# A change to a kernel

A Trainium2 kernel in Tile for eight cores. Each change is traced through the code before it is run; then its result is given, and at the end why.

## The inputs

From the reference program:

~~~python
kernel_name = 'mk_flamingo_gated_d1_seqx_r8_0d9f3b'
~~~

The reference program's inputs, by name, type and shape, before any split over the cores:

~~~text
x: bfloat16 [16, 64, 256]
ctx_2048: bfloat16 [16, 64, 256]
g_xattn: bfloat16 [1]
g_ffn: bfloat16 [1]
L0_xattn_wq: bfloat16 [256, 2048]
L0_xattn_wk: bfloat16 [256, 512]
L0_xattn_wv: bfloat16 [256, 512]
L0_xattn_wo: bfloat16 [2048, 256]
L0_xattn_wk_ctx: bfloat16 [256, 512]
L0_xattn_wv_ctx: bfloat16 [256, 512]
L0_xattn_q_norm_w: bfloat16 [128]
L0_xattn_k_norm_w: bfloat16 [128]
L0_ffn_gate_w: bfloat16 [256, 768]
L0_ffn_up_w: bfloat16 [256, 768]
L0_ffn_down_w: bfloat16 [768, 256]
L0_ffn_gate_scale: bfloat16 [768]
L0_ffn_up_scale: bfloat16 [768]
L0_ffn_down_scale: bfloat16 [256]
~~~

## The kernel

This version passes the check below.

~~~python
import ml_dtypes
import numpy as np
from concourse import bass, mybir
from concourse.libnrt import (
    PhysicalAddress,
    get_dma_mask_from_physical,
    logical_to_physical_core_id,
)
_ALL = ("core_a", "core_b", "hbm")
BF = mybir.dt.bfloat16
F32 = mybir.dt.float32
U16 = mybir.dt.uint16
ACTF = mybir.ActivationFunctionType
OP = mybir.AluOpType
AX = mybir.AxisListType
ET = mybir.EngineType
ORDER = """
bn D
ag D
ve D
xce D
rs G
cTt P
cTc A
dgx D
kwc D
xTt P
kpC P
xTc A
kpS P
we D
ksqC A
kevS A
ckt D
kstC P
wa D
qp0 P
kseC A
ksqS A
kpwC G
krS D
qc0 A
kstS P
qp1 P
kseS A
qsq0 D
kpwS G
bcC P
cq D
qc1 A
qst0 P
rtS P
qse0 D
bceC A
qsq1 D
qpw0 G
bcS P
ruS A
ktcC D
qst1 P
rsS P
tg A
qse1 A
bceS A
ws G
qr1 D
swC P
rvS A
vp1 P
ktcS D
kspC A
kspS D
qp2 P
qr0 D
gs A
qpw1 G
qk1 P
qc2 A
wfo D
qp3 P
vc1 A
mx1 D
qsq2 G
vp0 P
qc3 A
nb1 D
qr2 D
qk0 P
ex12 A
qr3 G
ex10 A
qsq3 D
qst2 P
ex13 A
mx0 D
qst3 P
ex11 A
qse3 A
qse2 A
nb0 D
warm 1
pt1 P
vc0 D
ex00 A
qk2 P
ex02 A
ptc1 D
qpw2 G
ex03 A
xad P
mx2 D
pv1 P
ex01 A
ss1 P
aoe1 A
qpw3 G
rc1 D
pt0 P
nb2 D
bp1 P
ex21 A
ptc0 D
qk3 P
ex23 A
rbc1 D
ex20 A
pv0 P
ex22 A
mx3 D
ss0 P
ao1 G
aoe0 A
pt2 P
rc0 D
nb3 D
bp0 P
ptc2 D
ex32 A
rbc0 D
ex30 A
ss2 P
wo1 P
ex33 A
rc2 D
rc30 D
pt30 P
ao0 D
bp30 P
ex31 A
bp2 P
ptc30 D
rbc30 D
pv2 P
rbc2 A
pv30 P
rc31 D
pt31 P
wo0 P
ao30 D
ptc31 A
ao2 D
bp31 P
wo30 P
rbc31 A
pv31 P
wo2 P
ao31 D
wo31 P
"""
PN = ()
def input_shard_spec():
    return {
        "x": (_ALL, None, None),
        "ctx_2048": (_ALL, None, None),
        "L0_ffn_gate_w": (_ALL, None),
        "L0_ffn_up_w": (_ALL, None),
        "L0_ffn_down_w": (_ALL, None),
    }
def _consts():
    hd, L = 128, 64
    inv = 1.0 / 10000.0 ** (np.arange(0, hd, 2, dtype=np.float32) / hd)
    fr = np.outer(np.arange(L, dtype=np.float32), inv)
    emb = np.concatenate([fr, fr], -1)
    cos, sin = np.cos(emb), np.sin(emb)
    sgn = np.where(np.arange(hd) < 64, 1.0, -1.0)
    ident = np.eye(128)
    swap = np.roll(ident, 64, axis=0)
    rows = np.arange(128)[:, None] % 64
    mask = np.where(np.arange(64)[None, :] > rows, -1e30, 0.0)
    out = np.concatenate([ident, swap, mask, cos.T, (sin * sgn).T], 1)
    return out.astype(ml_dtypes.bfloat16)
def kernel(tc, ins, outs):
    nc = tc.nc
    out = outs[0]
    x = ins["x"].rearrange("b l d -> (b l) d")
    ctx = ins["ctx_2048"].rearrange("b l d -> (b l) d")
    cst_d = nc.inline_tensor(_consts(), name="cst_tab")
    with (
        tc.sbuf_pool(name="sb", bufs=1) as sb,
        tc.sbuf_pool(name="wk", bufs=4) as wk,
        tc.tile_pool(name="dr", bufs=1, space=bass.MemoryType.DRAM) as dr,
        tc.psum_pool(name="psb", bufs=2) as psb,
        tc.psum_pool(name="pss", bufs=2) as pss,
        tc.psum_pool(name="pst", bufs=2) as pst,
        tc.psum_pool(name="pso", bufs=1) as pso,
        tc.psum_pool(name="psa", bufs=1) as psa,
        tc.manual_schedule(engines={ET.PE, ET.Activation, ET.DVE, ET.Pool, ET.SP}),
    ):
        def T(shape, dt=BF, name=None):
            return sb.tile(shape, dt, name=name)
        x_sb = T([128, 256], name="x_sb")
        nc.sync.dma_start(out=x_sb[:], in_=x)
        c_sb = T([128, 256], name="c_sb")
        nc.scalar.dma_start(out=c_sb[:], in_=ctx)
        cst = T([128, 448], name="cst")
        nc.sync.dma_start(out=cst[:, 0:128], in_=cst_d[:, 0:128])
        ident = cst[:, 0:128]
        swap = cst[:, 128:256]
        mask = cst[:, 256:320]
        cossinT = cst[:, 320:448]
        scr = T([128, 512], name="scr")
        nc.vector.memset(scr[:], 0.0)
        dmy = T([128, 1], F32, name="dmy")
        nc.scalar.activation(dmy[:], scr[:, 0:1], ACTF.Exp)
        def wload(name, key, c0, width):
            t = T([128, 2, width], name=name)
            nc.sync.dma_start(
                out=t[:],
                in_=ins[key].rearrange("(p k) n -> p k n", k=2)[:, :, c0 : c0 + width],
            )
            return t
        w_kc = wload("w_kc", "L0_xattn_wk_ctx", 0, 512)
        w_k = wload("w_k", "L0_xattn_wk", 0, 512)
        wf = T([96, 3, 256], name="wf")
        for m, key in enumerate(("L0_ffn_gate_w", "L0_ffn_up_w", "L0_ffn_down_w")):
            nc.sync.dma_start(
                out=wf[:, m, :],
                in_=ins[key].rearrange("r c -> (r c)").rearrange("(p c) -> p c", p=96),
            )
        nc.sync.dma_start(out=cst[:, 128:448], in_=cst_d[:, 128:448])
        w_q = [None] * 4
        w_q[0] = wload("w_q0", "L0_xattn_wq", 0, 512)
        w_q[1] = wload("w_q1", "L0_xattn_wq", 512, 512)
        w_vc = wload("w_vc", "L0_xattn_wv_ctx", 0, 512)
        w_v = wload("w_v", "L0_xattn_wv", 0, 512)
        gg = T([128, 2], name="gg")
        for i, key in enumerate(("g_xattn", "g_ffn")):
            nc.sync.dma_start(
                out=gg[:, i : i + 1], in_=ins[key][None, :].to_broadcast([128, 1])
            )
        for i in range(2, 4):
            w_q[i] = wload(f"w_q{i}", "L0_xattn_wq", 512 * i, 512)
        fsc = T([96, 3, 256], name="fsc")
        for m, key in enumerate(("L0_ffn_gate_scale", "L0_ffn_up_scale")):
            nc.sync.dma_start(
                out=fsc[:, m, :],
                in_=ins[key].rearrange("(q c) -> q c", q=3)[None, :, :].to_broadcast([32, 3, 256]),
            )
        nc.sync.dma_start(
            out=fsc[:, 2, :], in_=ins["L0_ffn_down_scale"][None, :].to_broadcast([96, 256])
        )
        w_o = T([128, 16, 256], name="w_o")
        wo_src = ins["L0_xattn_wo"].rearrange("(h d) n -> d h n", d=128)
        for i in range(4):
            nc.sync.dma_start(
                out=w_o[:, 4 * i : 4 * i + 4, :], in_=wo_src[:, 4 * i : 4 * i + 4, :]
            )
        qkw = T([128, 2], name="qkw")
        for i, key in enumerate(("L0_xattn_k_norm_w", "L0_xattn_q_norm_w")):
            nc.gpsimd.dma_start(out=qkw[:, i : i + 1], in_=ins[key][:, None])
        mhalf = T([128, 8], F32, name="mhalf")
        nc.gpsimd.memset(mhalf[:], -0.5)
        ones = T([128, 1], name="ones")
        nc.gpsimd.memset(ones[:], 1.0)
        gath = T([128, 8, 256], name="gath")
        gw = T([128, 2, 768], name="gw")
        uw = T([128, 2, 768], name="uw")
        dw = T([128, 6, 256], name="dw")
        wd = dr.tile([3, 24576], BF, name="wd")
        accb = psa.tile([128, 512], F32, name="accb", tag="acc")
        acc = accb[:, 0:256]
        def mm(o, l, r, start, stop):
            nc.tensor.matmul(o, l, r, start=start, stop=stop, skip_group_check=True)
        def warm(n, start=False):
            for _ in range(n):
                mm(accb[:, 288:512], scr[:, 0:128], scr[:, 0:224], start, True)
        warm(14, True)
        V = {}
        def per_partition(e, o, i, s):
            if e == "A":
                nc.scalar.activation(o, i, ACTF.Copy, scale=s)
            else:
                nc.vector.tensor_scalar_mul(o, i, s)
        def DG(e):
            return nc.vector if e == "D" else nc.gpsimd
        def copy(e, o, i):
            (nc.scalar.copy if e == "A" else nc.vector.tensor_copy)(o, i)
        def ps_t(shape, dt=BF):
            return pst.tile(shape, dt, name="tps", tag="t")
        def norm_stats(src, p):
            def bn():
                V[p + "st"] = T([128, 6], F32, name=p + "st")
                nc.vector.bn_stats(V[p + "st"][:], src())
            def ag():
                V[p + "mv"] = T([128, 2], F32, name=p + "mv")
                nc.vector.bn_aggr(V[p + "mv"][:], V[p + "st"][:])
            def ve():
                V[p + "ve"] = T([128, 1], F32, name=p + "ve")
                nc.vector.tensor_scalar_add(V[p + "ve"][:], V[p + "mv"][:, 1:2], 1e-5)
            def rs():
                V[p + "rs"] = T([128, 1], F32, name=p + "rs")
                nc.gpsimd.tensor_tensor(
                    V[p + "rs"][:], V[p + "ve"][:], mhalf[:, 0:1], op=OP.pow
                )
            def xce(e="D"):
                V[p + "xc"] = T([128, 256], name=p + "xc")
                DG(e).tensor_scalar(
                    V[p + "xc"][:], src(), scalar1=V[p + "mv"][:, 0:1], scalar2=None,
                    op0=OP.subtract,
                )
            def dgx(e="D"):
                V[p + "dg"] = T([128, 128], name=p + "dg")
                per_partition(e, V[p + "dg"][:], ident, V[p + "rs"][:])
            return bn, ag, ve, rs, xce, dgx
        def cols2(t, k):
            return t[:].rearrange("t (p k) -> t k p", k=2)[:, k, :]
        bn, ag, ve, rs, xce, dgx = norm_stats(lambda: x_sb[:], "l1")
        cT = T([128, 2, 128], name="cT")
        xT = T([128, 2, 128], name="xT")
        def cTt():
            V["cTp"] = ps_t([128, 2, 128])
            for k in range(2):
                nc.tensor.transpose(V["cTp"][:, k, :], cols2(c_sb, k), ident)
        def xTt():
            V["xTp"] = ps_t([128, 2, 128], F32)
            for k in range(2):
                mm(V["xTp"][:, k, :], cols2(V["l1xc"], k), V["l1dg"][:], True, True)
        qkwf = T([128, 2], F32, name="qkwf")
        ktab = T([128, 2, 64], name="ktab")
        qtab = T([128, 2, 64], name="qtab")
        def kwc():
            nc.vector.tensor_scalar_mul(qkwf[:, 0:1], qkw[:, 0:1], float(np.sqrt(128.0)))
        def ckt(e):
            per_partition(e, ktab[:].rearrange("p a b -> p (a b)"), cossinT, qkwf[:, 0:1])
        def cq(e):
            copy(e, qkwf[:, 1:2], qkw[:, 1:2])
            per_partition(e, qtab[:].rearrange("p a b -> p (a b)"), cossinT, qkwf[:, 1:2])
        wfv = wf[:].rearrange("p m c -> p (m c)")
        eb = T([96, 768], U16, name="eb")
        mg = T([96, 768], name="mg")
        big = T([96, 768], F32, name="bigm")
        wr0 = T([96, 768], name="wr0")
        wr = T([96, 3, 256], name="wr")
        tg = T([128, 2], F32, name="tg")
        def we():
            nc.vector.tensor_scalar(
                eb[:], wfv.bitcast(U16), scalar1=0x7F80, scalar2=None, op0=OP.bitwise_and
            )
            nc.vector.tensor_scalar(
                mg[:], eb[:].bitcast(BF), scalar1=2.0**-6, scalar2=1.5 * 2.0**20,
                op0=OP.max, op1=OP.mult,
            )
        def wa(e):
            DG(e).tensor_add(big[:], wfv, mg[:])
        def ws(e):
            DG(e).tensor_sub(wr0[:], big[:], mg[:])
        nident = T([96, 96], name="nident")
        def nid(e):
            nc.gpsimd.tensor_scalar_mul(nident[:], ident[0:96, 0:96], -1.0)
        def wr_(m0, m1):
            n = (m1 - m0) * 256
            c = slice(m0 * 256, m1 * 256)
            ps = V["wr", m0] = ps_t([96, n], F32)
            mm(ps[:], ident[0:96, 0:96], mg[:, c], True, False)
            mm(ps[:], ident[0:96, 0:96], wfv[:, c], False, False)
            mm(ps[:], nident[:], mg[:, c], False, True)
        def wc(m0, m1, e):
            copy(e, wr0[:, m0 * 256 : m1 * 256], V["wr", m0][:])
        def tgf():
            nc.scalar.activation(tg[:], gg[:], ACTF.Tanh)
        def gs(e):
            per_partition(e, fsc[:, 2, :], fsc[:, 2, :], tg[0:96, 1:2])
        def wfo(e):
            DG(e).tensor_mul(
                wr[:].rearrange("p m c -> p (m c)"), wr0[:],
                fsc[:].rearrange("p m c -> p (m c)"),
            )
            nc.sync.dma_start(
                out=wd[:, :].rearrange("m (p c) -> p m c", p=96), in_=wr[:]
            )
        kT = T([128, 4, 2, 128], name="kT")
        ksT = T([128, 4, 2, 128], name="ksT")
        Vt = T([128, 2, 512], name="Vt")
        def f2(t):
            return t[:].rearrange("p h n -> p (h n)")
        def kp(z):
            src, w = ((cT, w_kc), (xT, w_k))[z == "S"]
            ps = V["kp" + z] = psb.tile([128, 4, 128], F32, name="kps", tag="big")
            for h in range(4):
                for k in range(2):
                    mm(ps[:, h, :], w[:, k, h * 128 : h * 128 + 128], src[:, k, :], k == 0, k == 1)
        def kev(e):
            V["kb"] = wk.tile([128, 4, 128], BF, name="kb")
            copy(e, V["kb"][:], V["kpS"][:])
        def ksq(z, e):
            src = V["kpC"] if z == "C" else V["kb"]
            sq = V["ksq" + z] = wk.tile([128, 4, 128], BF, name="ksq")
            if e == "A":
                nc.scalar.activation(sq[:], src[:], ACTF.Square)
            else:
                DG(e).tensor_mul(sq[:], src[:], src[:])
        def kst(z):
            if z == "C":
                ps = ps_t([128, 260], F32)
            else:
                ps = pso.tile([128, 260], F32, name="bcS", tag="o")
            V["bc" + z] = ps
            for h in range(4):
                mm(ps[:, 256 + h : 257 + h], V["ksq" + z][:, h, :], ones[:], True, True)
        def eps_add(e, name, src):
            V[name] = wk.tile([128, 4], F32, name="sse")
            if e == "A":
                nc.scalar.activation(V[name][:], src, ACTF.Copy, bias=128e-6)
            else:
                nc.vector.tensor_scalar_add(V[name][:], src, 128e-6)
        def rsqrt(name, src, dt=F32):
            V[name] = wk.tile([128, 4], dt, name="rq" if dt == F32 else "rk")
            nc.gpsimd.tensor_tensor(V[name][:], V[src][:], mhalf[:, 0:4], op=OP.pow)
        def wide(ps):
            return ps[:, 0:256].bitcast(BF).rearrange("p (t n) -> p t n", n=128)
        def col_bc(o, col):
            nc.tensor.transpose(o, col.to_broadcast([128, 128]), ident)
        def bc(z):
            for h in range(4):
                col_bc(wide(V["bc" + z])[:, h, :], V["rk" + z][:, h : h + 1])
        def bce(z, e):
            V["bs" + z] = T([128, 4, 128], name="bs" + z)
            copy(e, V["bs" + z][:], wide(V["bc" + z]))
        def bl(t):
            return t[:].rearrange("p h (b l) -> p h b l", b=2)
        def ktcC():
            nc.vector.scalar_tensor_tensor(
                kT[:, :, :, 0:64], bl(V["kpC"]), qkwf[:, 0:1], bl(V["bsC"]),
                op0=OP.mult, op1=OP.mult,
            )
        def swC():
            ps = V["swC"] = ps_t([128, 4, 128], F32)
            mm(ps[:], swap, kT[:, :, :, 0:64], True, True)
        def kspC(e):
            copy(e, ksT[:, :, :, 0:64], bl(V["swC"]))
        def rope(e, src, tab, name):
            t = wk.tile([128, 2, 8, 64], BF, name=name)
            DG(e).tensor_mul(
                t[:],
                src.unsqueeze(1).to_broadcast([128, 2, 8, 64]),
                tab[:].unsqueeze(2).to_broadcast([128, 2, 8, 64]),
            )
            return t
        def krS(e):
            V["ktu"] = rope(e, V["kb"][:].rearrange("p h (b l) -> p (h b) l", b=2), ktab, "ktu")
        def rot(i):
            ps = V["rot", i] = ps_t([128, 4, 128], F32)
            tu = V["ktu"]
            for j in range(2):
                mm(ps[:].rearrange("p h n -> p (h n)"), (ident, swap)[i ^ j],
                   tu[:, j].rearrange("p h l -> p (h l)"), j == 0, j == 1)
        def rev(i, e):
            V["rsb", i] = T([128, 4, 128], name=f"rsb{i}")
            copy(e, f2(V["rsb", i]), f2(V["rot", i]))
        def ktS(i, e):
            DG(e).tensor_mul(
                (kT, ksT)[i][:, :, :, 64:128], bl(V["rsb", i]), bl(V["bsS"])
            )
        def vp(b):
            pool, tag = ((pso, "o"), (psb, "big"))[b]
            ps = pool.tile([128, 512], F32, name="vps", tag=tag)
            for half, (src, w) in enumerate(((cT, w_vc), (xT, w_v))):
                for k in range(2):
                    mm(ps[half * 64 : half * 64 + 64, :], src[:, k, b * 64 : b * 64 + 64],
                       w[:, k, :], k == 0, k == 1)
            V["vp", b] = ps
        def vc(b, e):
            per_partition(e, Vt[:, b, :], V["vp", b][:], tg[:, 0:1])
        def qp(g):
            ps = pss.tile([128, 4, 128], F32, name="qps", tag="s")
            for h in range(4):
                for k in range(2):
                    mm(ps[:, h, :], w_q[g][:, k, h * 128 : h * 128 + 128], xT[:, k, :],
                       k == 0, k == 1)
            V["qp", g] = ps
        def qc(g, e):
            qb = V["qb", g] = wk.tile([128, 2, 4, 64], BF, name="qb")
            copy(e, qb[:].rearrange("p b h l -> p h b l"),
                 V["qp", g][:].rearrange("p h (b l) -> p h b l", b=2))
        def qsq(g, e):
            qb = V["qb", g]
            sqq = V["sqq", g] = wk.tile([128, 2, 4, 64], BF, name="sqq")
            if e == "A":
                nc.scalar.activation(sqq[:], qb[:], ACTF.Square)
            else:
                DG(e).tensor_mul(sqq[:], qb[:], qb[:])
        def qr(g, e):
            V["qt", g] = rope(
                e, V["qb", g][:].rearrange("p b h l -> p (b h) l"), qtab, "qt"
            )
        def qst(g):
            fl = V["sqq", g][:].rearrange("p b h l -> p (b h l)")
            for t in range(4):
                c = 256 + 4 * g + t
                mm(accb[:, c : c + 1], fl[:, t * 128 : t * 128 + 128], ones[:], True, True)
        def qk(g):
            sc = V["sc", g] = psb.tile([128, 4, 128], F32, name="sc", tag="big")
            qt = V["qt", g]
            for t in range(4):
                b, j = divmod(t, 2)
                for i, kk in enumerate((kT, ksT)):
                    mm(sc[:, t, :],
                       qt[:, i, 4 * b + 2 * j : 4 * b + 2 * j + 2, :].rearrange("p h l -> p (h l)"),
                       kk[:, g, b, :], i == 0, False)
                mm(sc[:, t, 64:128], ident, mask, False, True)
        def mx(g):
            V["nm", g] = wk.tile([128, 4], F32, name="nm")
            nc.vector.tensor_reduce(
                V["nm", g][:], V["sc", g][:], axis=AX.X, op=OP.max, negate=True
            )
        def nb(g):
            V["nb", g] = wk.tile([128, 4], F32, name="nb")
            nc.vector.tensor_mul(V["nb", g][:], V["nm", g][:], V["rq", g][:])
            V["P", g] = wk.tile([128, 4, 128], BF, name="P")
            V["sm", g] = wk.tile([128, 4], F32, name="sm")
            V["rc", g] = wk.tile([128, 4], BF, name="rc")
            V["PT", g] = wk.tile([128, 4, 128], BF, name="PT")
            V["aoT", g] = wk.tile([128, 4, 2, 64], BF, name="aoT")
        def ex(g, t):
            nc.scalar.activation(
                V["P", g][:, t, :], V["sc", g][:, t, :], ACTF.Exp,
                bias=V["nb", g][:, t : t + 1], scale=V["rq", g][:, t : t + 1],
                **({"accum_out": V["sm", g][:, t : t + 1]} if g == 3 or g in PN else {}),
            )
        def bj(t, h):
            v = t.rearrange("p (b j) n -> p b j n", b=2)
            return v if h is None else v[:, :, h : h + 1, :]
        def tiles(h):
            return range(4) if h is None else (h, h + 2)
        def pn(g, e):
            Pn = wk.tile([128, 4, 128], BF, name="Pn")
            if e == "G":
                nc.gpsimd.tensor_mul(
                    Pn[:], V["P", g][:],
                    V["rcf", g][:].unsqueeze(2).to_broadcast([128, 4, 128]),
                )
            else:
                for t in range(4):
                    per_partition(e, Pn[:, t, :], V["P", g][:, t, :], V["rcf", g][:, t : t + 1])
            V["P", g] = Pn
        def ss(g):
            ps = V["rb", g, None] = pss.tile([128, 260], F32, name="rb", tag="s")
            for t in range(4):
                mm(ps[:, 256 + t : 257 + t], V["PT", g][:, t, :], ones[:], True, True)
        def rc(g, h):
            if g in PN:
                V["rcf", g] = wk.tile([128, 4], F32, name="rcf")
                nc.vector.reciprocal(V["rcf", g][:], V["sm", g][:])
                return
            if h is None:
                src, dst = V["rb", g, None][:, 256:260], V["rc", g][:]
            else:
                src, dst = V["sm", g][:, h::2], V["rc", g][:, h::2]
            with nc.allow_low_precision("1/rowsum feeds a bf16 matmul"):
                nc.vector.reciprocal(dst, src)
        def rbw(g, h):
            return wide(V["rb", g, None]) if h is None else V["rb", g, h][:]
        def bp(g, h):
            if h is not None:
                V["rb", g, h] = pss.tile([128, 2, 128], BF, name="rb", tag="s")
            for i, t in enumerate(tiles(h)):
                col_bc(rbw(g, h)[:, i, :], V["rc", g][:, t : t + 1])
        def by_b(ps):
            return ps.rearrange("p (b j) n -> p b j n", b=2)
        def rbc(g, h, e):
            if ("rbs", g) not in V:
                V["rbs", g] = wk.tile([128, 4, 128], BF, name="rbs")
            copy(e, bj(V["rbs", g][:], h), by_b(rbw(g, h)))
        def pt(g, h):
            ts = tiles(h)
            tp = V["ptp", g, h] = ps_t([128, len(ts), 128])
            for i, t in enumerate(ts):
                nc.tensor.transpose(tp[:, i, :], V["P", g][:, t, :], ident)
        def ptc(g, h, e):
            copy(e, bj(V["PT", g][:], h), by_b(V["ptp", g, h][:]))
        def pv(g, h):
            pool, tag = (pso, "o") if h is None else (psb, "big")
            n = 2 if h is None else 1
            ps = V["ao", g, h] = pool.tile([128, 2, n * 128], F32, name="ao", tag=tag)
            for b in range(2):
                j = 0 if h is None else h
                mm(ps[:, b, :], Vt[:, b, g * 128 : g * 128 + 128],
                   V["PT", g][:, 2 * b + j : 2 * b + j + n, :].rearrange("p a n -> p (a n)"),
                   True, True)
        def aoe(g, e):
            V["aou", g] = wk.tile([128, 2, 256], BF, name="aou")
            copy(e, V["aou", g][:], V["ao", g, None][:])
        def ao(g, h, e):
            a, b = (0, 4) if h is None else (2 * h, 2 * h + 2)
            if g in PN:
                copy(e, V["aoT", g][:].rearrange("p h b l -> p b h l"),
                     V["ao", g, None][:].rearrange("p b (h l) -> p b h l", l=64))
                return
            src = V.get(("aou", g), V["ao", g, h])
            DG(e).tensor_mul(
                V["aoT", g][:, a:b, :, :].rearrange("p h b l -> p b h l"),
                src[:].rearrange("p b (h l) -> p b h l", l=64),
                bj(V["rbs", g][:], h).rearrange("p b j (i l) -> p b (j i) l", i=2),
            )
        def xad():
            mm(acc, ident, x_sb[:], True, False)
        def wo(g, h):
            for i in range(4) if h is None else (2 * h, 2 * h + 1):
                mm(acc, V["aoT", g][:, i].rearrange("p b l -> p (b l)"),
                   w_o[:, g * 4 + i, :], False, g == 3 and i == 3)
        run = {
            "bn": lambda e: bn(), "ag": lambda e: ag(), "ve": lambda e: ve(),
            "rs": lambda e: rs(), "xce": xce, "dgx": dgx,
            "cTt": lambda e: cTt(), "xTt": lambda e: xTt(),
            "cTc": lambda e: copy(e, cT[:], V["cTp"][:]),
            "xTc": lambda e: copy(e, xT[:], V["xTp"][:]),
            "kwc": lambda e: kwc(), "ckt": ckt,
            "cq": cq, "we": lambda e: we(), "wa": wa, "ws": ws,
            "nid": nid, "wrG": lambda e: wr_(0, 2), "wrD": lambda e: wr_(2, 3),
            "wcG": lambda e: wc(0, 2, e), "wcD": lambda e: wc(2, 3, e),
            "tg": lambda e: tgf(), "gs": gs, "wfo": wfo,
            "kevS": kev, "krS": krS, "ktcC": lambda e: ktcC(), "swC": lambda e: swC(),
            "kspC": kspC, "rtS": lambda e: rot(0), "rsS": lambda e: rot(1),
            "ruS": lambda e: rev(0, e), "rvS": lambda e: rev(1, e),
            "ktcS": lambda e: ktS(0, e), "kspS": lambda e: ktS(1, e), "xad": lambda e: xad(),
        }
        for z in "CS":
            run["kp" + z] = lambda e, z=z: kp(z)
            run["ksq" + z] = lambda e, z=z: ksq(z, e)
            run["kst" + z] = lambda e, z=z: kst(z)
            run["kse" + z] = lambda e, z=z: eps_add(e, "kse" + z, V["bc" + z][:, 256:260])
            run["kpw" + z] = lambda e, z=z: rsqrt("rk" + z, "kse" + z, BF)
            run["bce" + z] = lambda e, z=z: bce(z, e)
            run["bc" + z] = lambda e, z=z: bc(z)
        for b in range(2):
            run[f"vp{b}"] = lambda e, b=b: vp(b)
            run[f"vc{b}"] = lambda e, b=b: vc(b, e)
        for g in range(4):
            run[f"qp{g}"] = lambda e, g=g: qp(g)
            run[f"qc{g}"] = lambda e, g=g: qc(g, e)
            run[f"qsq{g}"] = lambda e, g=g: qsq(g, e)
            run[f"qr{g}"] = lambda e, g=g: qr(g, e)
            run[f"qst{g}"] = lambda e, g=g: qst(g)
            run[f"qse{g}"] = lambda e, g=g: eps_add(
                e, f"qse{g}", accb[:, 256 + 4 * g : 260 + 4 * g]
            )
            run[f"qpw{g}"] = lambda e, g=g: rsqrt(("rq", g), f"qse{g}")
            run[f"qk{g}"] = lambda e, g=g: qk(g)
            run[f"mx{g}"] = lambda e, g=g: mx(g)
            run[f"nb{g}"] = lambda e, g=g: nb(g)
            for t in range(4):
                run[f"ex{g}{t}"] = lambda e, g=g, t=t: ex(g, t)
            for h in (None,) if g < 3 else (0, 1):
                s = str(g) if g < 3 else f"{g}{h}"
                run["ss" + s] = lambda e, g=g: ss(g)
                run["rc" + s] = lambda e, g=g, h=h: rc(g, h)
                run["bp" + s] = lambda e, g=g, h=h: bp(g, h)
                run["rbc" + s] = lambda e, g=g, h=h: rbc(g, h, e)
                run["pt" + s] = lambda e, g=g, h=h: pt(g, h)
                run["ptc" + s] = lambda e, g=g, h=h: ptc(g, h, e)
                run["pv" + s] = lambda e, g=g, h=h: pv(g, h)
                run["ao" + s] = lambda e, g=g, h=h: ao(g, h, e)
                run["pn" + s] = lambda e, g=g: pn(g, e)
                run["aoe" + s] = lambda e, g=g: aoe(g, e)
                run["wo" + s] = lambda e, g=g, h=h: wo(g, h)
        with tc.collective(
            replica_groups=[list(range(8))],
            shared_outs=[gw[:], uw[:], dw[:], gath[:]],
            sems=3,
        ) as cc:
            s_w, s_n, s_f = cc.sems
            for line in ORDER.split("\n"):
                if line.startswith("warm"):
                    warm(int(line.split()[1]))
                elif line:
                    name, e = line.split()
                    run[name](e)
            nc.scalar.activation(dmy[:], scr[:, 0:1], ACTF.Silu)
            inc = 0
            for m, dst in enumerate((gw, uw, dw)):
                inc += cc.remote_dma_broadcast_einops(
                    dst[:].rearrange("p a b -> p (a b)"),
                    wd[m].rearrange("(p f) -> p f", p=16),
                    remote_sem=s_w,
                    repeat="R p f -> S (R p) f",
                )
            cc.wait_inc(s_w, inc, acquire=[gw[:], uw[:], dw[:]])
            wps = pso.tile([128, 512], F32, name="wps", tag="o")
            for _ in range(6):
                mm(wps[:], scr[:, 0:128], scr[:], True, True)
            bn, ag, ve, rs, xce, dgx = norm_stats(lambda: acc, "l2")
            bn()
            ag()
            ve()
            rs()
            xce()
            dgx()
            hT = T([128, 2, 128], name="hT")
            hps = [ps_t([128, 128], F32) for _ in range(2)]
            for k in range(2):
                mm(hps[k][:], cols2(V["l2xc"], k), V["l2dg"][:], True, True)
            copy("A", hT[:, 0, :], hps[0][:])
            copy("D", hT[:, 1, :], hps[1][:])
            fT = T([128, 6, 128], name="fT")
            def proj(pool, tag, w, js):
                ps = pool.tile([128, len(js), 128], F32, name="ffp", tag=tag)
                wv = w[:].rearrange("p k (i j) -> p k j i", j=6)
                for i, j in enumerate(js):
                    for k in range(2):
                        mm(ps[:, i, :], wv[:, k, j, :], hT[:, k, :], k == 0, k == 1)
                return ps
            def down(js):
                for j in js:
                    mm(acc, fT[:, j, :], dw[:, j, :], False, j == 5)
            pieces = ((0, 1), (2, 3), (4,), (5,))
            gps = {}
            for i, js in enumerate(pieces):
                for n in {2: (2, 3), 3: ()}.get(i, (i,)):
                    gps[n] = proj(*((pso, "o") if n == 2 else (pss, "s")), gw, pieces[n])
                gp = gps[i]
                up = proj(*((psb, "big") if i < 2 else (pst, "t")), uw, js)
                sg = wk.tile([128, len(js), 128], BF, name="sg")
                nc.scalar.activation(sg[:], gp[:], ACTF.Silu)
                nc.vector.tensor_mul(fT[:, js[0] : js[-1] + 1, :], sg[:], up[:])
            for js in pieces:
                down(js)
            ot = T([128, 256], name="ot")
            nc.vector.tensor_copy(ot[:], acc)
            outv = out.rearrange("(r b) l d -> r (b l) d", r=8)
            for arm in tc.SwitchCoreId([ET.Pool, ET.SP, ET.Activation], n=128):
                me = arm.logical % 8
                base = arm.logical - me
                phys = [
                    logical_to_physical_core_id(base + r, arm.node_id_4)
                    for r in range(8)
                ]
                if me:
                    pa = PhysicalAddress.from_phys(phys[0], node_id=arm.node_id_4)
                    cc.remote_dma(
                        gath[:, me, :],
                        ot[:],
                        remote_sem=s_n if me < 4 else s_f,
                        pid=pa.pnc,
                        routing_id=pa.rid,
                        dma_engine_mask=get_dma_mask_from_physical(phys[me], phys[0]),
                    )
                else:
                    cc.wait_entry_barrier(synchronizes=[gath[:]])
                    nc.sync.dma_start(out=outv[0], in_=ot[:])
                    for sem, a, q in ((s_n, 1, nc.scalar), (s_f, 4, nc.sync)):
                        b = 4 if a == 1 else 8
                        total = sum(
                            bin(get_dma_mask_from_physical(p, phys[0])).count("1")
                            for p in phys[a:b]
                        )
                        cc.wait_inc(sem, total, acquire=[gath[:, a:b, :]])
                        q.dma_start(
                            out=outv[a:b].rearrange("r p d -> p r d"), in_=gath[:, a:b, :]
                        )
~~~

## The check

Each version is built for the chip and then run in the instruction-level simulator with its race detector on. The run must end, and the outputs must be finite and agree with the reference within bounds. A version can fail by a data race, a semaphore race, a deadlock, NaN or inf, wrong values, a read of memory that it has not written, or a refusal by the build. The simulator fills memory that was never written with NaN and refuses most reads of bytes that still belong to an earlier tile. Tile gives a tile its slot at its first write; tiles of one tag take their slots in the order in which the code first writes them, while other ready work may be reordered; a deadlock over slots is found when the kernel is built.

## Change 1, to the kernel above

~~~diff
--- before.py
+++ after.py
@@ -28,7 +28,7 @@
 kpC P
 xTc A
 kpS P
-we D
+we G
 ksqC A
 kevS A
 ckt D
@@ -352,11 +352,11 @@
         wr0 = T([96, 768], name="wr0")
         wr = T([96, 3, 256], name="wr")
         tg = T([128, 2], F32, name="tg")
-        def we():
-            nc.vector.tensor_scalar(
+        def we(e):
+            DG(e).tensor_scalar(
                 eb[:], wfv.bitcast(U16), scalar1=0x7F80, scalar2=None, op0=OP.bitwise_and
             )
-            nc.vector.tensor_scalar(
+            DG(e).tensor_scalar(
                 mg[:], eb[:].bitcast(BF), scalar1=2.0**-6, scalar2=1.5 * 2.0**20,
                 op0=OP.max, op1=OP.mult,
             )
@@ -467,7 +467,13 @@
         def rev(i, e):
             V["rsb", i] = T([128, 4, 128], name=f"rsb{i}")
             copy(e, f2(V["rsb", i]), f2(V["rot", i]))
+        def swS():
+            ps = V["swS"] = ps_t([128, 4, 128], F32)
+            mm(ps[:], swap, kT[:, :, :, 64:128], True, True)
         def ktS(i, e):
+            if "swS" in V:
+                copy(e, ksT[:, :, :, 64:128], bl(V["swS"]))
+                return
             DG(e).tensor_mul(
                 (kT, ksT)[i][:, :, :, 64:128], bl(V["rsb", i]), bl(V["bsS"])
             )
@@ -625,14 +631,14 @@
             "cTc": lambda e: copy(e, cT[:], V["cTp"][:]),
             "xTc": lambda e: copy(e, xT[:], V["xTp"][:]),
             "kwc": lambda e: kwc(), "ckt": ckt,
-            "cq": cq, "we": lambda e: we(), "wa": wa, "ws": ws,
+            "cq": cq, "we": we, "wa": wa, "ws": ws,
             "nid": nid, "wrG": lambda e: wr_(0, 2), "wrD": lambda e: wr_(2, 3),
             "wcG": lambda e: wc(0, 2, e), "wcD": lambda e: wc(2, 3, e),
             "tg": lambda e: tgf(), "gs": gs, "wfo": wfo,
             "kevS": kev, "krS": krS, "ktcC": lambda e: ktcC(), "swC": lambda e: swC(),
             "kspC": kspC, "rtS": lambda e: rot(0), "rsS": lambda e: rot(1),
             "ruS": lambda e: rev(0, e), "rvS": lambda e: rev(1, e),
-            "ktcS": lambda e: ktS(0, e), "kspS": lambda e: ktS(1, e), "xad": lambda e: xad(),
+            "swS": lambda e: swS(), "ktcS": lambda e: ktS(0, e), "kspS": lambda e: ktS(1, e), "xad": lambda e: xad(),
         }
         for z in "CS":
             run["kp" + z] = lambda e, z=z: kp(z)
@@ -725,12 +731,11 @@
             pieces = ((0, 1), (2, 3), (4,), (5,))
             gps = {}
             for i, js in enumerate(pieces):
-                for n in {2: (2, 3), 3: ()}.get(i, (i,)):
+                for n in {0: (0, 1), 2: (2, 3)}.get(i, ()):
                     gps[n] = proj(*((pso, "o") if n == 2 else (pss, "s")), gw, pieces[n])
-                gp = gps[i]
                 up = proj(*((psb, "big") if i < 2 else (pst, "t")), uw, js)
                 sg = wk.tile([128, len(js), 128], BF, name="sg")
-                nc.scalar.activation(sg[:], gp[:], ACTF.Silu)
+                nc.scalar.activation(sg[:], gps[i][:], ACTF.Silu)
                 nc.vector.tensor_mul(fT[:, js[0] : js[-1] + 1, :], sg[:], up[:])
             for js in pieces:
                 down(js)
~~~

### Trace

1. The hunks, in order.
   - ORDER: `we D` becomes `we G`, at the same place in the list.
   - `we()` becomes `we(e)`. Both `tensor_scalar` calls go through `DG(e)`, and touch `wfv` (from `wf`), `eb` and `mg`.
   - New `swS()` takes a `ps_t` tile (tag "t") and reads `kT[..., 64:128]`. `ktS` gains a branch on `"swS" in V`.
   - The `run` table: `"we": we` is passed directly, and an entry `"swS"` is added.
   - FFN loop: gate projections are made at i=0 for pieces 0 and 1 and at i=2 for pieces 2 and 3. The name `gp` is replaced by `gps[i]`. Tags "s" and "o" are touched.

2. Dispatch of `we`. The loop does `name, e = line.split()` and `run[name](e)`, so `we("G")` runs, and `DG("G")` returns `nc.gpsimd`. `we` is defined before the `run` table that names it. No call `we()` without an argument remains. Both instructions go to Pool.

3. Who writes the inputs of `we`? `wf` is `[96, 3, 256]`, filled by three `nc.sync.dma_start` calls, m = 0, 1, 2, each covering 256 columns of 96 partitions. `wfv` is the 768-column view, so every byte has a writer ahead of the first read. `eb` is written whole by the first Pool instruction and read whole by the second through `.bitcast(BF)`, both 2-byte types. `mg` is written whole, 96 by 768, before `wa D` and `ws G` read it.

4. Can the second Pool instruction read stale `eb`? The Trainium skill's GPSIMD page warns that consecutive Pool instructions are no barrier between the Q7 cores when one reads partitions that another core wrote. Here both cover partitions 0 to 95 at the same start, so core k (16k to 16k+15) reads only what it wrote itself. The dependency on `eb` is also recorded by Tile from the tile accesses, as is the one from Pool's `mg` to `wa` on DVE. No unordered pair arises.

5. Operand legality on Pool. `wf`, `eb` and `mg` all come from `sb`, which is SBUF, so the rule that Pool cannot touch PSUM is not met. The second call is max then mult with immediates, ordinary arithmetic of the kind the kernel already asks of Pool. The first is `bitwise_and` with `scalar1=0x7F80` on uint16. Can Pool do it? The Trainium skill describes raw-bit mode for DVE only, and does not say whether Pool takes a bitwise `tensor_scalar`. If the builder has such a restriction, the build would refuse. No printed line states one. This remains the open risk, not a finding.

6. Values. Were the AND executed as bits, 0x7F80 keeps the eight exponent bits of a bf16, giving a power of two (or zero). The max with 2^-6 lifts small ones, and the product with 1.5·2^20 has a two-bit significand, exact in bf16. Largest weights of ordinary size stay far from overflow. The result is identical to the DVE version's.

7. Pool queue around the new place. The sequence becomes `rs, we, kpwC, kpwS, qpw0, ws, ...`. `we` waits only for the `wf` DMAs, issued on sync before the collective section, so nothing on Pool that comes later is needed for it. `kpwC` needs `kseC` on ACT, which needs `kstC` on PE and `ksqC` on ACT. None of these needs `mg`. `wa D` is behind `ckt` on DVE and needs `mg`, while `we` depends on no later DVE work. No cycle forms. The delay to `kpwC` and the possible DVE/Pool port lock cost time only.

8. `swS`. ORDER has no line `swS`, so `V["swS"]` is never set. In `ktcS D` and `kspS D`, `"swS" in V` is False for both, and the old `tensor_mul` with `rsb` and `bsS` runs. The `swC` entry uses key `"swC"`, a different string. No tag-"t" tile is added, and the order of that tag is unchanged.

9. FFN loop by hand.
   - i=0: the dictionary gives (0, 1). gps[0] and gps[1] take tag "s", shape `[128, 2, 128]`, 1 KiB each in bank-sized slots. Then up0 takes "big"; Silu reads gps[0].
   - i=1: `.get(1, ())` gives nothing. up1 takes "big"; Silu reads gps[1], already made.
   - i=2: (2, 3). gps[2] takes "o", shape `[128, 1, 128]`; gps[3] takes "s". Then up2 takes "t".
   - i=3: nothing. up3 takes "t"; Silu reads gps[3].
   
   Every `gps[i]` exists before its read, with the shape of `js`.

10. Slots. Tag "s" has two: the last earlier users are rb for bp30 and bp31, freed by `rbc30` and `rbc31`. gps[0] and gps[1] take both. gps[3] reuses the slot of gps[0], whose reader is Silu at i=0. That Silu waits only for gps[0]'s matmuls, which precede on PE. `pso` has one slot: `wps` is written and never read, so it frees after its six matmuls, ahead of gps[2]. "big" holds up0 and up1 after `pv30` and `pv31`, read by `ao30` and `ao31`. "t" for up2 and up3 follows `hps`, read by the two copies to `hT`. On PE, gps[3] waiting for ACT's first Silu stands behind up0 and up1, which that Silu does not need beyond what is already issued. No deadlock.

11. PSUM bits and banks. Each `proj` tile owns its bank. Within it, `start` at k=0 for i=1 clears bits of the finished i=0 group only, which adds nothing later. Two gates pending at once sit in different slots, so ScalarE reading gps[0] while TensorE writes gps[1] meets no shared bank. `sg` (four slots of `wk`) and `fT` writes and the `down` order are unchanged: j runs 0 to 5 and stops at 5.

12. Weighing. The FFN reorder closes by slot count and by `gps` being filled before use; the swS branch is dead. The riskiest new access is Pool's `bitwise_and` on uint16: data and ordering close through the whole-tile write of `eb` and `mg` and the dependencies that Tile records, and only an unseen operand restriction could refuse it. The forecast is a pass, with refusal by the build as the main alternative.

Verdict before the run: it passes the check (chance of passing: 57 in 100).

### Result

The version was refused by the build.

~~~text
AssertionError: tensor_scalar on nc.gpsimd: op0=bitwise_and and op1=bypass must each be one of bypass, add, subtract, mult, max, min, is_equal, is_gt, is_ge, is_le, is_lt, the Pool engine's TENSOR_SCALAR op set (neuron-cc: NCC_IXCG966 "Instruction engine check failed (Pool)"; a bit-vector op pair is a Vector-engine-only form there, NCC_IBIR766). not_equal and the bit-vector ops run on nc.vector.tensor_scalar; divide, pow, mod and abs_max on neither engine's tensor_scalar
~~~

## Why change 1 failed

Another version passed the same check. Against the failing version:

~~~diff
--- before.py
+++ after.py
@@ -28,7 +28,7 @@
 kpC P
 xTc A
 kpS P
-we G
+we D
 ksqC A
 kevS A
 ckt D
~~~

The ORDER line `we G` sends both instructions of `we(e)` through `DG(e)`, which returns `nc.gpsimd` for any engine letter but "D". The first of them is `DG(e).tensor_scalar(eb[:], wfv.bitcast(U16), scalar1=0x7F80, scalar2=None, op0=OP.bitwise_and)`. The assertion names exactly this pair, `op0=bitwise_and and op1=bypass`, and lists what Pool's `tensor_scalar` takes: bypass, add, subtract, mult, max, min and five comparisons. `bitwise_and` is not in the list, so the build stops there. The second instruction, with `op0=OP.max, op1=OP.mult`, uses only listed operations and is not the cause.

The deciding rule comes from the message: among `tensor_scalar` calls, bit-vector operations run on `nc.vector.tensor_scalar`, not on Pool's. The skill pages agree in part, since raw-bit mode is described for the Vector engine, but they state no Pool operation set.

The repair changes `we G` to `we D`. `DG("D")` is `nc.vector`, so the AND goes back to the engine that has it. In the first passing kernel the hard-coded `nc.vector.tensor_scalar` in `we()` protected the same operands. This cures the fault: the refused instruction no longer exists, and `we(e)` stays parameterised.

On a chip. The build refuses this version, so no program exists and nothing reaches a chip.

The trace in hindsight. Step 5 reached the right instruction and asked the right question, then left it as "the open risk, not a finding", and step 12 forecast a pass. It noted that raw-bit mode is described for DVE only, yet gave that little weight against an engine change that moved precisely a bitwise operation. The printed code showed a hint: every elementwise operation that the passing ORDER places on Pool is a subtract, a multiply or `OP.pow` through `tensor_tensor`; the only bitwise one was written as `nc.vector.tensor_scalar`, outside `DG`.

Step 5 also called max then mult "the kind the kernel already asks of Pool"; no Pool instruction in the passing ORDER uses max, although the message does allow it.

Step 6 reasoned about values of an instruction that was never built. The conclusions of steps 8 and 9 stand: `swS` is never called, and each `gps[i]` exists before its read. The passing version differs only in the ORDER line, so it keeps both places.

To carry over. When a change moves a `tensor_scalar` from the Vector engine to Pool, check each `op0` and `op1` against Pool's operation set; a bit-vector operation such as `bitwise_and` is refused there.
